# A change to a kernel

A Trainium2 kernel in raw Bass. Each change is traced through the code before it is run; then its result is given, and at the end why.

## The inputs

From the reference program:

~~~python
kernel_name = 'mk_seq_postln_d2_jaxref_r8_99f123'
~~~

The reference program's inputs, by name, type and shape:

~~~text
L0_attn_x: float32 [8, 256, 128]
L0_attn_W_dkv: float32 [128, 32]
L0_attn_W_uk: float32 [32, 512]
L0_attn_W_uv: float32 [32, 512]
L0_attn_W_dq: float32 [128, 64]
L0_attn_W_uq: float32 [64, 512]
L0_attn_W_qr: float32 [64, 256]
L0_attn_W_kr: float32 [128, 32]
L0_attn_W_out: float32 [512, 128]
L0_attn_idx_wq: float32 [128, 256]
L0_attn_idx_wk: float32 [128, 64]
L0_attn_idx_w: float32 [4]
L0_attn_raw_delta: float32 [16]
L0_ffn_Wr: float32 [128, 8]
L0_ffn_br: float32 [8]
L0_ffn_W1: float32 [8, 128, 512]
L0_ffn_W2: float32 [8, 512, 128]
L1_attn_A: float32 [128, 16, 16]
L1_attn_Bp: float32 [128, 16]
L1_attn_Cp: float32 [128, 16]
L1_attn_Dp: float32 [128]
L1_attn_Wg: float32 [128, 128]
L1_attn_bg: float32 [128]
L1_attn_gamma: float32 [128]
L1_attn_beta: float32 [128]
L1_ffn_enc_W: float32 [128, 256]
L1_ffn_enc_b: float32 [256]
L1_ffn_s2c_W: float32 [256, 64]
L1_ffn_s2c_b: float32 [64]
L1_ffn_rW1: float32 [64, 64]
L1_ffn_rb1: float32 [64]
L1_ffn_rW2: float32 [64, 8]
L1_ffn_rb2: float32 [8]
L1_ffn_We1: float32 [8, 64, 128]
L1_ffn_be1: float32 [8, 128]
L1_ffn_We2: float32 [8, 128, 64]
L1_ffn_be2: float32 [8, 64]
L1_ffn_c2s_W: float32 [64, 256]
L1_ffn_c2s_b: float32 [256]
L1_ffn_dec_W: float32 [256, 128]
L1_ffn_dec_b: float32 [128]
L1_ffn_ln_g: float32 [128]
L1_ffn_ln_b: float32 [128]
~~~

## The kernel

This version passes the check below. Parts that the changes do not touch are left out, as marked.

~~~python
from contextlib import ExitStack
import numpy as np
import concourse.bass as bass
from concourse import mybir
F32 = mybir.dt.float32
BF16 = mybir.dt.bfloat16
U32 = mybir.dt.uint32
I32 = mybir.dt.int32
ALU = mybir.AluOpType
ACT = mybir.ActivationFunctionType
AX = mybir.AxisListType.X
B, L, D = 8, 256, 128
NT = B * L // 128
NH = 8
SCALE = 96.0 ** -0.5
BIG = 1.0e30
LOW = -3.0e38
class Tok:
    def __init__(self, queue):
        self.queue, self.used, self.value = queue, False, 0
    def target(self):
        return self.queue.sem, self.value
class Group:
    def __init__(self, sem):
        self.sem, self.count, self.used = sem, 0, False
    def target(self):
        return self.sem, 16 * self.count
class Queue:
    def __init__(self, sem, chained):
        self.sem, self.items, self.chained, self.last = sem, [], chained, None
    def __call__(self, fn, *waits):
        tok = Tok(self)
        if self.chained:
            waits += (self.last,) if self.last else ()
            self.last = tok
        for w in waits:
            w.used = True
        self.items.append((waits, fn, tok))
        return tok
    def dma(self, group, fn, *waits):
        for w in waits:
            w.used = True
        group.count += 1
        self.items.append((waits, fn, group))
        return group
    def hold(self, *waits):
        for w in waits:
            w.used = True
        self.items.append((waits, None, None))
    def count(self):
        n = 0
        for _, _, tok in self.items:
            if isinstance(tok, Tok) and tok.used:
                n += 1
                tok.value = n
    def write(self, eng):
        reached = {}
        for waits, fn, tok in self.items:
            for w in waits:
                sem, value = w.target()
                if reached.get(id(sem), 0) < value:
                    eng.wait_ge(sem, value)
                    reached[id(sem)] = value
            if fn is None:
                continue
            ins = fn(eng)
            if isinstance(tok, Group):
                ins.then_inc(tok.sem, 16)
            elif tok.used:
                ins.then_inc(self.sem, 1)
class Banks:
    def __init__(self, banks):
        self.banks, self.free, self.at = banks, [() for _ in banks], 0
    def take(self):
        n = self.at % len(self.banks)
        self.at += 1
        free = self.free[n]
        assert free is not None
        self.free[n] = None
        return n, self.banks[n], free
    def give(self, n, *toks):
        self.free[n] = toks
def constants():
    cols, at = [], {}
    def put(name, a):
        a = np.asarray(a, np.float32).reshape(128, -1)
        start = sum(c.shape[1] for c in cols)
        cols.append(a)
        at[name] = (start, start + a.shape[1])
    p = np.arange(128)
    put("ident", np.eye(128))
    put("d8", p[:, None] % 8 == np.arange(8)[None])
    put("rep", p[:, None] % 8 == p[None] % 8)
    put("iotap", np.stack([p, p + 128], 1))
    put("iota8", np.broadcast_to(np.arange(8), (128, 8)))
    half = 16
# ... lines 97 to 112 left out
    for r in range(4):
        for t0 in ([192 + 16 * r] + ([64 + 16 * r] if r < 2 else [])):
            tok = t0 + 4 * j + tt
            s0 = (t0 // 64 - 1) * 64
            sl = s0 + np.arange(128)
            ok = (sl[None] >= tok[:, None] - 63) & (sl[None] <= tok[:, None])
            col = np.arange(128)
            near = (col[None] // 32 == tt[:, None]) & (col[None] % 32 < tok[:, None] - 63)
# ... lines 121 to 130 left out
CONST, CAT = constants()
PACK = (("Wp", 128), ("Wi", 384), ("WuqT", 256), ("WukT", 128), ("WuvT", 128), ("Wout", 512), ("Wq2", 512), ("wix", 4), ("rd", 17))
PACK_AT, PACK_COLS = {}, 0
# ... lines 134 to 136 left out
def attention(nc, ctx, sem, group, queues, bank, a, c, ident, X0, XT, Y, g_c, g_x0, g_x, stats, load_x):
    PE, S, V, G, SP = queues
    def sb(name, shape, dt=F32):
        return ctx.enter_context(nc.sbuf_tensor(name, shape, dt))
# ... lines 141 to 143 left out
    WP = sb("WP", [128, PACK_COLS])
    def w(name, rows=slice(0, 128)):
        return WP[rows, PACK_AT[name][0]:PACK_AT[name][1]]
    Wp, Wi, Wq2 = w("Wp"), w("Wi"), w("Wq2", slice(0, 64))
    WuqT, WukT, WuvT, Wout = [w(n).rearrange("p (k r) -> p k r", k=4) for n in ("WuqT", "WukT", "WuvT", "Wout")]
    wix, RD = w("wix"), w("rd")
# ... lines 150 to 157 left out
    RT = sb("RT", [128, 2, 2, 2, 16])
    GT = sb("GT", [128, 32])
    t = S(lambda e: e.activation(RD, RD, ACT.Exp, scale=-1.0), g_w)
    t = V(lambda e: e.tensor_scalar(RD, RD, 1.0, None, ALU.add), t)
    t = V(lambda e: e.reciprocal(RD, RD), t)
    t1 = S(lambda e: e.activation(sd[:, :], RD, ACT.Sin, scale=float(np.float32(2 * np.pi)), bias=c("mpi")), t, g_c)
    t2 = S(lambda e: e.activation(cd[:, :], RD, ACT.Sin, scale=float(np.float32(np.pi))), t)
    t = V(lambda e: e.tensor_tensor(cd[:, :], cd[:, :], cd[:, :], ALU.mult), t2)
    t = V(lambda e: e.tensor_scalar(cd[:, :], cd[:, :], -2.0, 1.0, ALU.mult, ALU.add), t)
    rope = c("rope").rearrange("p (k i) -> p k i", i=16)
    t3 = V(lambda e: e.tensor_tensor(ra[:, :, :], rope, cd[:, 0:16].unsqueeze(1).to_broadcast([128, 8, 16]), ALU.mult), t, g_c)
    t4 = V(lambda e: e.tensor_tensor(rb[:, :, :], rope, sd[:, 0:16].unsqueeze(1).to_broadcast([128, 8, 16]), ALU.mult), t1)
    rav = ra[:, :, :].rearrange("p (k f) i -> p k f i", f=2)
    rbv = rb[:, :, :].rearrange("p (k f) i -> p k f i", f=2)
    RTv = RT[:, :, :, :, :].rearrange("p a k f i -> p (a k) f i")
    t5 = V(lambda e: e.tensor_tensor(RTv[:, :, 0, :], rav[:, :, 0, :], rbv[:, :, 1, :], ALU.subtract), t3, t4)
    t_rt = V(lambda e: e.tensor_tensor(RTv[:, :, 1, :], rbv[:, :, 0, :], rav[:, :, 1, :], ALU.add), t3, t4)
    t = V(lambda e: e.tensor_scalar(GT[:, :], c("h1"), cd[:, 16:17], None, ALU.mult), t)
    t = V(lambda e: e.tensor_tensor(GT[:, :], GT[:, :], c("h3"), ALU.add), t)
    t_gt = V(lambda e: e.scalar_tensor_tensor(out=GT[:, :], in0=c("h2"), scalar=sd[:, 16:17], in1=GT[:, :],
                                              op0=ALU.mult, op1=ALU.add), t)
    for f in range(2):
        r = slice(64 * f, 64 * f + 64)
        n, bk, free = pring.take()
        for k in range(4):
# ... lines 183 to 188 left out
    for f in range(2):
        r = slice(64 * f, 64 * f + 64)
        n, bk, free = pring.take()
        for k in range(4):
# ... lines 193 to 199 left out
    QT = sb("QT", [128, 2, NH * 512])
# ... lines 201 to 203 left out
    AB = sb("AB", [128, 4, 288])
    M = sb("M", [128, 4, 288])
    SRC = sb("SRC", [128, 4, 64])
    RS = sb("RS", [128, 4, 64])
# ... lines 208 to 216 left out
    Kf = sb("Kf", [128, 2, 128])
    RL = sb("RL", [128, 4, 192])
    I1 = sb("I1", [128, 3, 192])
    V8 = sb("V8", [128, 3, 32])
    IX = sb("IX", [128, 3, 32], U32)
    IXb = sb("IXb", [128, 3, 32], BF16)
    KL = sb("KL", [128, 2, 512])
    KF = sb("KF", [128, 2, 2, 32])
    KG = sb("KG", [128, 2, 4, 3, 128], BF16)
    CK = sb("CK", [128, 2, 4, 32])
    CM = sb("CM", [128, 2, 2, 32])
    BC = sb("BC", [128, 2, 6144], BF16)
    NB = 5
    OH = sb("OH", [128, NB, 512], BF16)
    OH2 = sb("OH2", [64, NB, 512], BF16)
    Gs = sb("Gs", [128, NB, 512])
    Vg = sb("Vg", [128, NB, 4, 32])
    P = sb("P", [128, NB, 288])
    mx = sb("mx", [128, NB, 4])
    PT = sb("PT", [128, NB, 384])
    pcT = sb("pcT", [128, 2, 2, 128])
    idxd = nc.dram_tensor("idxd", [B, 192 * 32], BF16, kind="Internal").ap()
    G(lambda e: e.memset(Kt[:, :, :], 0.0))
    t_zero = G(lambda e: e.memset(Kf[:, :, :], 0.0))
    ready, far, ended = {}, {}, {}
    def prepare(p):
        q = p % 2
        before = ended.get(("prepare", p - 1), ()) + ended.get(("attend", 2 * p - 3), ())
        for queue in (PE, S, V, G, SP):
            queue.hold(*before)
        xs = slice(512 * p, 512 * p + 512)
        def project(w, rows, dst, eng):
            n, bk, free = pring.take()
            t = PE(lambda e: e.matmul(bk[0:rows, :], w, XT[:, xs], start=True, stop=True), g_x[p], g_w, *free)
            if eng is S:
                t = S(lambda e: e.activation(dst, bk[0:rows, :], ACT.Copy), t)
            else:
                t = V(lambda e: e.tensor_copy(dst, bk[0:rows, :]), t)
            pring.give(n, t)
            return t
# ... lines 257 to 261 left out
        def best(k, rows_of, width, mask):
            banks = []
            m = 128 if width == 192 else 64
            for f in range(2):
                n, bk, free = pring.take()
                r = slice(64 * f, 64 * f + 64)
                first = (t_ki, t_q0, t_q1) + free
                for g in range(2):
                    for o, b in rows_of:
                        tq = 256 * b + m
                        t = PE(lambda e, r=r, g=g, o=o, b=b, tq=tq, bk=bk: e.matmul(
                            bk[o:o + m, g * width:g * width + width], qiT[r, g, tq:tq + m],
                            kiT[r, 256 * b:256 * b + width], start=True, stop=True), *first)
                        first = ()
                t = S(lambda e, f=f, bk=bk: e.activation(
                    RL[:, f:4:2, 0:width], bk[:, 0:2 * width].rearrange("p (h s) -> p h s", h=2), ACT.Relu), t, *used_rl)
                pring.give(n, t)
                banks.append(t)
            I = I1[:, k, 0:width]
            t = V(lambda e: e.scalar_tensor_tensor(out=I, in0=RL[:, 0, 0:width], scalar=wix[:, 0:1], in1=mask,
                                                   op0=ALU.mult, op1=ALU.add), *banks)
            for h in range(1, 4):
                t = V(lambda e, h=h: e.scalar_tensor_tensor(out=I, in0=RL[:, h, 0:width], scalar=wix[:, h:h + 1], in1=I,
                                                            op0=ALU.mult, op1=ALU.add), t)
            used_rl[:] = [t]
            yield
            for r in range(4):
                v8 = V8[:, k, 8 * r:8 * r + 8]
                t = V(lambda e, v8=v8: e.max(v8, I), t)
                t = V(lambda e, v8=v8, r=r: e.max_index(IX[:, k, 8 * r:8 * r + 8], v8, I), t)
                if r < 3:
                    t = V(lambda e, v8=v8: e.match_replace(I, v8, I, LOW), t)
                if r == 1:
                    yield
# ... lines 296 to 301 left out
        def keep(o):
            b = 2 * p + o
            SP.dma(g_i[o], lambda e: e.dma_start(idxd[b, 2048:6144].rearrange("(t k) -> t k", k=32), IXb[:, o, :]), t_i[o])
            SP.dma(g_i[o], lambda e: e.dma_start(idxd[b, 0:2048].rearrange("(t k) -> t k", k=32),
                                                 IXb[64 * o:64 * o + 64, 2, :]), t_i[2])
            far[b] = g_i[o]
            if b == 0:
                spread(0)
# ... lines 310 to 313 left out
        n, bk, free = pring.take()
# ... lines 315 to 322 left out
        S(lambda e, bk=bk: e.activation(CM[:, q, :, :], bk[:, 256:320].rearrange("p (o f) -> p o f", o=2), ACT.Copy), t)
# ... lines 324 to 331 left out
        for i in range(4):
            n, bk, free = pring.take()
            t = PE(lambda e, i=i, bk=bk: e.matmul(bk[:, :], cqT[:, 128 * i:128 * i + 128], Wq2, start=True, stop=True),
                   t_cq, t_wabs, *free)
            t_z = S(lambda e, i=i, bk=bk: e.activation(M[:, i, 32:288], bk[:, 256:512], ACT.Copy), t)
            t_qa = V(lambda e, i=i, bk=bk: e.tensor_copy(Qtok[:, i, :, 32:64],
                                                         bk[:, 0:256].rearrange("p (h f) -> p h f", h=NH)), t_z)
# ... lines 339 to 341 left out
        S(lambda e: e.activation(AB[:, :, :], M[:, :, :], ACT.Abs), t_z)
        S(lambda e: e.activation(AB[:, :, :], AB[:, :, :], ACT.Exp, scale=-1.0))
        yield
        t = S(lambda e: e.activation(AB[:, :, :], AB[:, :, :], ACT.Ln, bias=1.0))
        t_m = V(lambda e: e.scalar_tensor_tensor(out=M[:, :, :], in0=M[:, :, :], scalar=0.0, in1=AB[:, :, :],
                                                 op0=ALU.max, op1=ALU.add), t)
        yield
        def part3(k):
            return KG[:, q, :, k, 0:64]
        def both(k):
            return KG[:, q, :, k, :].rearrange("p i (r f) -> p i r f", r=2)
        def twice(s):
            return s.unsqueeze(2).to_broadcast([128, 4, 2, 64])
# ... lines 355 to 362 left out
        for o in range(2):
            mk = M[:, 2 * o:2 * o + 2, 0:32].rearrange("p i (f j) -> p i f j", f=2)
            cs, sn = [RT[:, :, 0, f, :].unsqueeze(2).to_broadcast([128, 2, 2, 16]) for f in range(2)]
            G(lambda e, mk=mk, cs=cs: e.tensor_tensor(ka[:, :, :, :], mk, cs, ALU.mult), t_m, t_rt)
            G(lambda e, mk=mk, sn=sn: e.tensor_tensor(kb[:, :, :, :], mk, sn, ALU.mult))
            G(lambda e, o=o: e.tensor_tensor(Kt[:, 2 * o:2 * o + 2, 96:112], ka[:, :, 0, :], kb[:, :, 1, :], ALU.subtract))
            G(lambda e, o=o: e.tensor_tensor(Kt[:, 2 * o:2 * o + 2, 112:128], kb[:, :, 0, :], ka[:, :, 1, :], ALU.add))
        t_kt = G(lambda e: e.tensor_copy(Kf[:, :, 0:32], Kt[:, 0:4:2, 96:128]))
        n, bk, free = pring.take()
        for i in range(4):
            t = PE(lambda e, i=i, bk=bk: e.transpose(bk[:, 128 * i:128 * i + 128], Kt[:, i, :], ident), t_kt, *free)
        t_kl = S(lambda e, bk=bk: e.activation(KL[:, q, :], bk[:, :], ACT.Copy), t)
        pring.give(n, t_kl)
        n, bk, free = pring.take()
        for o in range(2):
            t = PE(lambda e, o=o, bk=bk: e.transpose(bk[:, 128 * o:128 * o + 128], Kf[:, o, :], ident), *free)
        t_kf = S(lambda e, bk=bk: e.activation(KF[:, q, :, :], bk[:, 0:256].rearrange("p (o s) -> p o s", o=2)[:, :, 64:96], ACT.Copy), t)
        pring.give(n, t_kf)
        yield
        t_qt = {}
        for i in range(4):
            mq = M[:, i, 32:288].rearrange("p (h f j) -> p h f j", h=NH, f=2)
            def tab(k, f, i=i):
                return RT[:, i % 2, k, f, :].unsqueeze(1).unsqueeze(1).to_broadcast([128, NH, 2, 16])
            done = []
            for k in range(2):
                E = V if (k == 0 and i % 2) else G
                x_a, x_b = (pa, pb) if E is G else (qa, qbuf)
                E(lambda e, mq=mq, k=k, tab=tab, x_a=x_a: e.tensor_tensor(x_a[:, :, :, :], mq, tab(k, 0), ALU.mult), t_m, t_rt)
                E(lambda e, mq=mq, k=k, tab=tab, x_b=x_b: e.tensor_tensor(x_b[:, :, :, :], mq, tab(k, 1), ALU.mult))
                at = 96 if k else 0
                E(lambda e, i=i, at=at, x_a=x_a, x_b=x_b: e.tensor_tensor(Qtok[:, i, :, at:at + 16], x_a[:, :, 0, :], x_b[:, :, 1, :], ALU.subtract))
                t = E(lambda e, i=i, at=at, x_a=x_a, x_b=x_b: e.tensor_tensor(Qtok[:, i, :, at + 16:at + 32], x_b[:, :, 0, :], x_a[:, :, 1, :], ALU.add))
                if k == 0:
                    E(lambda e, i=i, x_a=x_a, x_b=x_b: e.tensor_tensor(Qtok[:, i, :, 64:80], x_b[:, :, 0, :], x_a[:, :, 1, :], ALU.add))
                    t = E(lambda e, i=i, x_a=x_a, x_b=x_b: e.tensor_tensor(Qtok[:, i, :, 80:96], x_b[:, :, 1, :], x_a[:, :, 0, :], ALU.subtract))
                done.append(t)
            yield
            for f in range(2):
                n, bk, free = pring.take()
                for h in range(4):
                    t = PE(lambda e, i=i, f=f, h=h, bk=bk: e.transpose(bk[:, 128 * h:128 * h + 128], Qtok[:, i, 4 * f + h, :], ident),
                           *(free + tuple(done) + (t_qa,) if h == 0 else ()))
                dst = QT[:, q, :].rearrange("p (g h t) -> p h g t", h=NH, t=4)[:, 4 * f:4 * f + 4, 32 * i:32 * i + 32, :]
                src = bk[:, :].rearrange("p (h g t) -> p h g t", h=4, t=4)
                t_qt[i, f] = S(lambda e, dst=dst, src=src: e.activation(dst, src, ACT.Copy), t)
                pring.give(n, t_qt[i, f])
            ready[p, i] = (t_qt[i, 0], t_qt[i, 1], t_kl, t_kf, t_kg, t_ck)
            yield
        ended["prepare", p] = (t, t_qt[3, 1], t_kg, t_kt, g_i[0], g_i[1]) + tuple(done)
    g_b = [group(f"g_b{b}") for b in range(B)]
    slot, state = {}, {}
    def spread(b):
        SP.dma(g_b[b], lambda e: e.dma_start(BC[:, b % 2, :], idxd[b, :].partition_broadcast(128)), far[b],
               *ended.get(("onehot", b - 2), ()))
    def old(name, k, *keys):
        return tuple(slot[name, k % NB, key] for key in keys if (name, k % NB, key) in slot)
    def one_hot(b, r, k):
        t0 = 16 * r
        if t0 < 64:
            return
        cols = slice((t0 - 64) * 32, (t0 - 64) * 32 + 512)
        t = V(lambda e: e.tensor_scalar(OH[:, k % NB, :], BC[:, b % 2, cols], c("iotap")[:, 0:1], None, ALU.is_equal),
              g_b[b], *old("OH", k, "pe"))
        if t0 >= 192:
            t = V(lambda e: e.tensor_scalar(OH2[:, k % NB, :], BC[0:64, b % 2, cols], c("iotap", slice(0, 64))[:, 1:2], None,
                                            ALU.is_equal))
        state["OH", b, r] = t
        if r == 15:
            ended["onehot", b] = (t,)
    def gather(b, r, k):
        t0, o, q = 16 * r, b % 2, (b // 2) % 2
        if t0 < 64:
            return
        n, bk, free = ring.take()
        two = t0 >= 192
        first = (state["OH", b, r],) + ready[b // 2, 2 * o + r // 8] + free
        for f in range(3):
            t = PE(lambda e, f=f: e.matmul(bk[:, :], KG[:, q, 2 * o, f, :], OH[:, k % NB, :], start=(f == 0),
                                           stop=(f == 2 and not two)), *(first if f == 0 else ()))
        if two:
            for f in range(3):
                t = PE(lambda e, f=f: e.matmul(bk[:, :], KG[0:64, q, 2 * o + 1, f, :], OH2[:, k % NB, :], start=False,
                                               stop=(f == 2)))
        slot["OH", k % NB, "pe"] = t
        t = V(lambda e: e.tensor_tensor(Gs[:, k % NB, :].rearrange("p (t k) -> p t k", k=32),
                                        bk[:, :].rearrange("p (t k) -> p t k", k=32),
                                        GT[:, :].unsqueeze(1).to_broadcast([128, 16, 32]), ALU.mult), t, t_gt,
              *old("Gs", k, "pe"))
        ring.give(n, t)
        state["Gs", b, r] = t
    def widths(r):
        t0 = 16 * r
        far_, future = t0 >= 64, 64 <= t0 < 96
        return (128 if far_ else 96), far_, future
    def score(b, r, k):
        t0, o, q = 16 * r, b % 2, (b // 2) % 2
        tq = 256 * o + t0
        near, far_, future = widths(r)
        s0 = 256 * o + (max(t0 // 64 - 1, 0)) * 64
        width = near + (128 if far_ else 0) + (32 if future else 0)
        n, bk, free = ring.take()
        rows = QT[:, q, 8 * tq:8 * tq + 128]
        t = PE(lambda e: e.matmul(bk[:, 0:near], rows, KL[:, q, s0:s0 + near], start=True, stop=True),
               *(ready[b // 2, 2 * o + r // 8] + free))
        if far_:
            for j in range(4):
                t = PE(lambda e, j=j: e.matmul(bk[32 * j:32 * j + 32, 128:256], QT[:, q, 8 * tq + 32 * j:8 * tq + 32 * j + 32],
                                               Gs[:, k % NB, 128 * j:128 * j + 128], start=True, stop=True),
                       *((state["Gs", b, r],) if j == 0 else ()))
            if future:
                t = PE(lambda e: e.matmul(bk[:, 256:288], rows, KF[:, q, o, :], start=True, stop=True))
        waits = (t,) + old("P", k, "pe")
        Pr, m = P[:, k % NB, 0:width], mx[:, k % NB, :]
        if far_:
            mask = c(f"mask{t0 if future else r % 4}")
            t = V(lambda e: e.tensor_tensor_reduce(out=Pr, in0=bk[:, 0:width], in1=mask, scale=1.0, scalar=LOW, op0=ALU.add,
                                                   op1=ALU.max, accum_out=m[:, 0:1]), *waits)
            src = Pr
        else:
            t = V(lambda e: e.tensor_reduce(m[:, 0:1], bk[:, 0:width], AX, ALU.max), *waits)
            src = bk[:, 0:width]
        t2 = V(lambda e: e.tensor_scalar(m[:, 1:2], m[:, 0:1], -SCALE, None, ALU.mult), t)
        t3 = S(lambda e: e.activation(Pr, src, ACT.Exp, scale=SCALE, bias=m[:, 1:2], accum_out=m[:, 2:3]), t2)
        ring.give(n, t if far_ else t3)
        state["E", b, r] = t3
    def values_turned(b, r, k):
        if not widths(r)[1]:
            return
        n, bk, free = ring.take()
        for j in range(4):
            t = PE(lambda e, j=j: e.transpose(bk[:, 32 * j:32 * j + 32], Gs[32:64, k % NB, 128 * j:128 * j + 128],
                                              ident[32:64, 32:64]), *((state["Gs", b, r],) + free if j == 0 else ()))
        slot["Gs", k % NB, "pe"] = t
        t = S(lambda e: e.activation(Vg[:, k % NB, :, :], bk[:, 0:128].rearrange("p (j f) -> p j f", j=4), ACT.Copy), t,
              *old("PT", k, "pe"))
        ring.give(n, t)
        state["Vg", b, r] = t
    def scale_rows(b, r, k):
        near, far_, future = widths(r)
        width = near + (128 if far_ else 0) + (32 if future else 0)
        Pr, m = P[:, k % NB, 0:width], mx[:, k % NB, :]
        V(lambda e: e.reciprocal(m[:, 3:4], m[:, 2:3]), state["E", b, r])
        state["P", b, r] = V(lambda e: e.tensor_scalar(Pr, Pr, m[:, 3:4], None, ALU.mult))
    def turn(b, r, k):
        near, far_, future = widths(r)
        n, bk, free = ring.take()
        t = PE(lambda e: e.transpose(bk[0:near, 0:128], P[:, k % NB, 0:near], ident), state["P", b, r], *free)
        if far_:
            t = PE(lambda e: e.transpose(bk[:, 128:256], P[:, k % NB, 128:256], ident))
        if future:
            t = PE(lambda e: e.transpose(bk[0:32, 256:384], P[:, k % NB, 256:288], ident))
        slot["P", k % NB, "pe"] = t
        waits = (t,) + old("PT", k, "pe")
        if far_:
            t = S(lambda e: e.activation(PT[:, k % NB, 0:256], bk[:, 0:256], ACT.Copy), *waits)
            if future:
                t = S(lambda e: e.activation(PT[0:32, k % NB, 256:384], bk[0:32, 256:384], ACT.Copy))
        else:
            t = S(lambda e: e.activation(PT[0:near, k % NB, 0:128], bk[0:near, 0:128], ACT.Copy), *waits)
        ring.give(n, t)
        state["PT", b, r] = t
    def value(b, r, k):
        o, q = b % 2, (b // 2) % 2
        near, far_, future = widths(r)
        if r % 4 == 0:
            state["pc"] = pcring.take()
        n, bk, free = state["pc"]
        i = r // 4
        v = CK[0:near, q, 2 * o, :] if i < 2 else CM[:, q, o, :] if i == 2 else CK[:, q, 2 * o + 1, :]
        if i == 3:
            v = CK[:, q, 2 * o + 1, :]
        col = 128 * (r % 4)
        t = PE(lambda e: e.matmul(bk[0:32, col:col + 128], v, PT[0:near, k % NB, 0:128], start=True, stop=not far_),
               state["PT", b, r], *(free if r % 4 == 0 else ()))
        if far_:
            for j in range(4):
                t = PE(lambda e, j=j: e.matmul(bk[0:32, col + 32 * j:col + 32 * j + 32], Vg[:, k % NB, j, :],
                                               PT[:, k % NB, 128 + 32 * j:160 + 32 * j], start=False,
                                               stop=(j == 3 and not future)),
                       *((state["Vg", b, r],) if j == 0 else ()))
        if future:
            t = PE(lambda e: e.matmul(bk[0:32, col:col + 128], CM[0:32, q, o, :], PT[0:32, k % NB, 256:384], start=False,
                                      stop=True))
        slot["PT", k % NB, "pe"] = t
        if r % 4 == 3:
            f, s = r // 8, (r // 4) % 2
            for x in range(4):
                t2 = V(lambda e, x=x: e.tensor_copy(
                    pcT[32 * x:32 * x + 32, f, :, 64 * s:64 * s + 64].rearrange("p h (g t) -> p h g t", t=4),
                    bk[0:32, :].rearrange("p (g h t) -> p h g t", h=NH, t=4)[:, x:NH:4, :, :]), t,
                    *ended.get(("out", f), ()))
            pcring.give(n, t2)
            state["pcT"] = t2
    def project_out(b, f):
        i = 2 * b + f
        n, bk, free = pring.take()
        for h in range(2):
            t = PE(lambda e, h=h: e.matmul(bk[:, 0:128], pcT[:, f, h, :], Wvo[:, h, :], start=(h == 0), stop=(h == 1)),
                   *((state["pcT"], t_wvo) + free if h == 0 else ()))
        ended["out", f] = (t,)
        t = V(lambda e: e.tensor_tensor(Y[:, i, :], bk[:, 0:128], X0[:, i, :], ALU.add), t, g_x0)
        pring.give(n, t)
        t = stats(i, t)
        if f == 1:
            ended["attend", b] = (ended["out", 0][0], ended["out", 1][0], t)
        return t
    for _ in prepare(0):
        pass
    steps = [(b, r) for b in range(B) for r in range(16)]
    STAGES = ((0, one_hot), (1, gather), (2, score), (2, values_turned), (3, scale_rows), (3, turn), (4, value))
    LAST = 4
    preparing = None
    for k in range(len(steps) + LAST + 1):
        for lag, stage in sorted(STAGES, key=lambda s: -s[0]):
            if 0 <= k - lag < len(steps):
                b, r = steps[k - lag]
                if stage is one_hot and r == 0 and b < B - 1 and b % 2 == 0:
                    spread(b + 1)
                if stage is one_hot and r == 0 and b % 2 == 1 and b < B - 1:
                    state["spread"] = b + 1
                stage(b, r, k - lag)
        if k > LAST and (k - LAST - 1) % 8 == 7:
            b, r = steps[k - LAST - 1]
            t = project_out(b, r // 8)
        if k % 32 == LAST + 2 and k // 32 < 3:
            preparing = prepare(k // 32 + 1)
        if preparing is not None:
            if next(preparing, "end") == "end":
                preparing = None
        if state.get("spread") is not None and state["spread"] in far:
            spread(state["spread"])
            state["spread"] = None
    return t
def experts(nc, ctx, sem, group, queues, bank, a, c, ident, X0, XT, Y, transposed, stats):
    PE, S, V, G, SP = queues
    E, NF = 8, 512
    TS = NT + E - 1
    def sb(name, shape, dt=F32):
        return ctx.enter_context(nc.sbuf_tensor(name, shape, dt))
# ... lines 603 to 609 left out
    before = sb("before", [128, 128], BF16)
# ... lines 611 to 628 left out
    NB = 3
    Xs = sb("Xs", [128, NB, 128])
    XsT = sb("XsT", [128, NB, 128])
    H = sb("H", [128, NB, NF])
    HT = sb("HT", [128, NB, 4, 128])
    Ys = sb("Ys", [128, NB, 128])
    Yg = sb("Yg", [128, NT, 128])
    xs_d = nc.dram_tensor("xs_d", [TS * 128, 128], F32, kind="Internal").ap()
    ys_d = nc.dram_tensor("ys_d", [TS * 128, 128], F32, kind="Internal").ap()
# ... lines 638 to 658 left out
    n, bk, free = ring.take()
    for i in range(NT):
        PE(lambda e, i=i, bk=bk: e.matmul(bk[:, E * i:E * i + E], one[0:1, :], br[:, :], start=True, stop=False),
           *((t_xt, g_r, t_one) + free if i == 0 else ()))
# ... lines 663 to 666 left out
        V(lambda e, i=i: e.max(top[:, i, :], route[:, i, :]), t)
        V(lambda e, i=i: e.max_index(topi[:, i, :], top[:, i, :], route[:, i, :]))
# ... lines 669 to 672 left out
    n, bk, free = ring.take()
    hots = hotb[:, :, :].rearrange("p i e -> p (i e)")
    PE(lambda e, bk=bk: e.matmul(bk[:, 0:128], before[:, :], hots, start=True, stop=False), t_hot, t_one, *free)
# ... lines 676 to 679 left out
    n, bk, free = ring.take()
# ... lines 681 to 695 left out
        G.dma(g_s, lambda e, i=i: e.indirect_dma_start(xs_d, bass.IndirectOffsetOnAxis(posu[:, i:i + 1], 0), X0[:, i, :], None),
              t_pos, g_z)
# ... lines 698 to 706 left out
    def load(k):
        SP.dma(g_ld[k], lambda e: e.dma_start(Xs[:, k % NB, :], xs_d[128 * k:128 * k + 128, :]), g_s,
               *([st["x", k - NB]] if k >= NB else []))
    def first(k):
        n, bk, free = ring.take()
# ... lines 712 to 715 left out
        n, bk2, free = ring.take()
        def mm(e):
            at[k] = e.value_load(tei[0:1, k:k + 1], min_val=0, max_val=(E - 1) * NF)
            return e.matmul(bk2[:, :], XsT[:, k % NB, :], W1[:, bass.ds(at[k], NF)], start=True, stop=True)
# ... lines 720 to 723 left out
    def second(k):
        n, bk, free = ring.take()
        for f in range(4):
            t = PE(lambda e, f=f: e.transpose(bk[:, 128 * f:128 * f + 128], H[:, k % NB, 128 * f:128 * f + 128], ident),
                   *((st["g", k],) + free if f == 0 else ()))
        st["ht", k] = t
        t = V(lambda e: e.tensor_copy(HT[:, k % NB, :, :], bk[:, :].rearrange("p (f t) -> p f t", f=4)), t,
              *([st["y", k - NB]] if k >= NB else []))
        ring.give(n, t)
        st["hts", k] = t
    def third(k):
        n, bk, free = ring.take()
        for f in range(4):
            t = PE(lambda e, f=f: e.matmul(bk[:, 0:128], HT[:, k % NB, f, :], W2[:, bass.ds(at[k] + 128 * f, 128)],
                                           start=(f == 0), stop=(f == 3)), *((st["hts", k], g_2) + free if f == 0 else ()))
        st["y", k] = t
        t = S(lambda e: e.activation(Ys[:, k % NB, :], bk[:, 0:128], ACT.Copy), t, *([g_st[k - NB]] if k >= NB else []))
        ring.give(n, t)
        SP.dma(g_st[k], lambda e: e.dma_start(ys_d[128 * k:128 * k + 128, :], Ys[:, k % NB, :]), t)
# ... lines 743 to 751 left out
        G.dma(g_g, lambda e, i=i: e.indirect_dma_start(Yg[:, i, :], None, ys_d, bass.IndirectOffsetOnAxis(posu[:, i:i + 1], 0)),
              *g_st)
# ... lines 754 to 758 left out
def scan(nc, ctx, sem, group, queues, bank, a, c, ident, X0, XT, Y, transposed, stats, normalise, mv):
    PE, S, V, G, SP = queues
    ring = Banks(bank[0:8])
    def sb(name, shape, dt=F32):
        return ctx.enter_context(nc.sbuf_tensor(name, shape, dt))
# ... lines 764 to 768 left out
    SC = sb("SC", [128, 304])
    Af = SC[:, 0:256].rearrange("p (g m) -> p g m", g=16)
    Bc, Cc, Dr = SC[:, 256:272], SC[:, 272:288], SC[:, 288:304]
    PA = [sb(f"PA{k}", [128, 16, 128]) for k in range(4)]
    PB = [sb(f"PB{k}", [128, 16, 128]) for k in range(2)]
# ... lines 774 to 778 left out
    BX = sb("BX", [128, 16, 128])
# ... lines 780 to 782 left out
    GA = sb("GA", [128, 2048])
    U = sb("U", [128, 16, 128])
    XP = sb("XP", [128, NT, 128])
    xg_d = nc.dram_tensor("xg_d", [128, 16, 128], F32, kind="Internal").ap()
    y_d = nc.dram_tensor("y_d", [128, 16, 128], F32, kind="Internal").ap()
# ... lines 788 to 795 left out
    n, bk, free = ring.take()
# ... lines 797 to 799 left out
    XG = GA
    for p in range(4):
        n, bk, free = ring.take()
# ... lines 803 to 816 left out
        n, bk, free = ring.take()
# ... lines 818 to 822 left out
    t_xp = G(lambda e: e.tensor_tensor(XP[:, :, :], XP[:, :, :], bet[:, :].unsqueeze(1).to_broadcast([128, NT, 128]), ALU.add), t_xp, g_w)
    def spread(eng, dst, src, *waits):
        return eng(lambda e: e.tensor_tensor(dst[:, :, :].rearrange("p g (i d) -> p g i d", d=8),
                                             src[:, :, :].unsqueeze(3).to_broadcast([128, 16, 16, 8]),
                                             c("d8").unsqueeze(1).unsqueeze(1).to_broadcast([128, 16, 16, 8]), ALU.mult), *waits)
    def turn_all(dst, src, *waits):
        for k in range(4):
# ... lines 830 to 833 left out
            E = S if k % 2 else V
# ... lines 835 to 841 left out
    def product(dst, lhs, rhs, *waits):
# ... lines 843 to 853 left out
        return ts, tv
    def columns(dst, lhs, src, k, m, *waits):
        n, bk, free = ring.take()
        for g in range(16):
            t = PE(lambda e, g=g: e.matmul(bk[:, m * g:m * g + m], lhs[:, g, :], src(g, m), start=True, stop=True), *(waits + free))
        t = V(lambda e: e.tensor_copy(dst[:, :, k:k + m], bk[:, 0:16 * m].rearrange("p (g m) -> p g m", g=16)), t)
        ring.give(n, t)
        return t
# ... lines 862 to 892 left out
    n, bk, free = ring.take()
# ... lines 894 to 898 left out
    t2 = G(lambda e: e.memset(Hk[:, 0:15, :], 0.0))
# ... lines 900 to 903 left out
    ES = BX
# ... lines 905 to 907 left out
        n, bk, free = ring.take()
# ... lines 909 to 914 left out
    def state_out(k):
        n, bk = taken[k]
        dst, src = ES[:, 4 * k:4 * k + 4, :], bk[:, :].rearrange("p (g q) -> p g q", g=4)
        if k % 2:
            return S(lambda e: e.activation(dst, src, ACT.Copy), got[k], *t_win)
        return V(lambda e: e.tensor_copy(dst, src), got[k], *t_win)
# ... lines 921 to 935 left out
    YC = PB[0]
    for k in range(4):
        n, bk, free = ring.take()
# ... lines 939 to 944 left out
        dst, src = YC[:, 4 * k:4 * k + 4, :], bk[:, :].rearrange("p (g q) -> p g q", g=4)
# ... lines 946 to 953 left out
    YT = GA
    SP.dma(g_y, lambda e: e.dma_start(YT[:, :].rearrange("p (i q) -> p i q", i=16), y_d), g_yd)
    for p in range(4):
        n, bk, free = ring.take()
# ... lines 958 to 965 left out
def scaled(V, G, X0, Y, XP, gam, normalise, stats, ts, t_xp):
    normalise(Y, 0, NT, ts)
    for p in range(4):
        V(lambda e, p=p: e.tensor_tensor(Y[:, 4 * p:4 * p + 4, :], Y[:, 4 * p:4 * p + 4, :],
                                         gam[:, :].unsqueeze(1).to_broadcast([128, 4, 128]), ALU.mult))
        t = V(lambda e, p=p: e.tensor_tensor(Y[:, 4 * p:4 * p + 4, :], Y[:, 4 * p:4 * p + 4, :], XP[:, 4 * p:4 * p + 4, :], ALU.add), t_xp)
        for i in range(4 * p, 4 * p + 4):
            t = stats(i, t)
    return t
def mixture(nc, ctx, sem, group, queues, bank, a, c, ident, X0, XT, Y, transposed, stats, normalise):
    PE, S, V, G, SP = queues
    E = 8
    def sb(name, shape, dt=F32):
        return ctx.enter_context(nc.sbuf_tensor(name, shape, dt))
# ... lines 980 to 1000 left out
    EN = sb("EN", [128, 2, 512])
    CT = sb("CT", [64, 2048])
    T1 = sb("T1", [64, 2048])
    LG = sb("LG", [128, NT, E])
# ... lines 1005 to 1012 left out
    HE = sb("HE", [128, E, 512])
    PR = sb("PR", [128, 2, 512])
    OF = sb("OF", [128, NT, 64])
    OT = sb("OT", [64, 2, 512])
    SM = sb("SM", [128, 2, 2, 512])
    XB = sb("XB", [128, NT, 128])
    g_w = [group(f"g_m{k}") for k in range(3)]
    def load(k, dst, src):
        SP.dma(g_w[k], lambda e: e.dma_start(dst, src))
    def col(s):
        return s.rearrange("(p o) -> p o", o=1)
    def row(s):
        return s.rearrange("(o n) -> o n", o=1)
# ... lines 1026 to 1054 left out
        n, bk, free = ring.take()
# ... lines 1056 to 1059 left out
        n, bk, free = ring.take()
# ... lines 1061 to 1067 left out
    def wide(s, k=E):
        return s.unsqueeze(2).to_broadcast([128, NT, k])
# ... lines 1070 to 1076 left out
        V(lambda e, i=i: e.max(top[:, i, :], LG[:, i, :]))
        V(lambda e, i=i: e.max_index(topi[:, i, :], top[:, i, :], LG[:, i, :]))
# ... lines 1079 to 1085 left out
        V(lambda e, k=k, dst=dst: e.tensor_tensor(dst[:, :, :], iota, wide(tf[:, :, k]), ALU.is_equal))
        V(lambda e, k=k, dst=dst: e.tensor_tensor(dst[:, :, :], dst[:, :, :], wide(w2[:, :, k]), ALU.mult))
# ... lines 1088 to 1114 left out
        n, bk, free = ring.take()
# ... lines 1116 to 1126 left out
        n, bk, free = ring.take()
# ... lines 1128 to 1137 left out
def program(nc, x, a, f0, a1, f1, const, out):
    with ExitStack() as ctx:
        def sb(name, shape, dt=F32):
            return ctx.enter_context(nc.sbuf_tensor(name, shape, dt))
        def sem(name):
            return ctx.enter_context(nc.semaphore(name))
        def group(name):
            return Group(sem(name))
        PE, S, V, G, SP = [Queue(sem(n), n in ("s_act", "s_dve", "s_pool"))
                           for n in ("s_pe", "s_act", "s_dve", "s_pool", "s_sp")]
        bank = [ctx.enter_context(nc.psum_tensor(f"bank{i}", [128, 512], F32)) for i in range(8)]
        C = sb("C", [128, CONST.shape[1]])
        def c(name, rows=slice(0, 128)):
            return C[rows, CAT[name][0]:CAT[name][1]]
        ident = c("ident")
        X0 = sb("X0", [128, NT, D])
        Y = sb("Y", [128, NT, D])
        XT = sb("XT", [128, NT * 128])
# ... lines 1156 to 1161 left out
        for p in range(4):
            SP.dma(g_x[p], lambda e, p=p: e.dma_start(XT[:, 512 * p:512 * p + 512], a["xT"][:, 512 * p:512 * p + 512]))
        def transposed(ring, src, p, *waits):
            n, bk, free = ring.take()
            for i in range(4):
                t = PE(lambda e, i=i: e.transpose(bk[:, i * 128:i * 128 + 128], src[:, 4 * p + i, :], ident),
                       *((free + waits) if i == 0 else ()))
            t = S(lambda e: e.activation(XT[:, p * 512:p * 512 + 512], bk[:, :], ACT.Copy), t)
            ring.give(n, t)
            return t
        def stats(i, *waits):
            t = V(lambda e: e.bn_stats(st6[:, i, :], Y[:, i, :]), *waits)
            return V(lambda e: e.bn_aggr(mv[:, i, :], st6[:, i, :]), t)
        def normalise(dst, lo, hi, *waits):
            t = S(lambda e: e.activation(rstd[:, lo:hi], mv[:, lo:hi, 1], ACT.Sqrt, bias=c("eps")), *waits)
            t = r = V(lambda e: e.reciprocal(rstd[:, lo:hi], rstd[:, lo:hi]), t)
            for i in range(lo, hi):
                t = V(lambda e, i=i: e.tensor_scalar(dst[:, i, :], Y[:, i, :], mv[:, i, 0:1], rstd[:, i:i + 1],
                                                     ALU.subtract, ALU.mult), r)
            return t
        def fence():
            ends = [q.items[-1][2] for q in (PE, S, V, G)]
            for q in (PE, S, V, G, SP):
                q.hold(*ends)
        def load_x():
            SP.dma(g_x0, lambda e: e.dma_start(X0[:, :, :], x.rearrange("b (h p) d -> p (b h) d", p=128)))
# ... lines 1188 to 1211 left out
        def _(eng):
            PE.write(eng)
        @block.scalar
        def _(eng):
            S.write(eng)
        @block.vector
        def _(eng):
            V.write(eng)
        @block.gpsimd
        def _(eng):
            G.write(eng)
        @block.sync
        def _(eng):
            SP.write(eng)
NAMES = ['L0_attn_x', 'L0_attn_W_dkv', 'L0_attn_W_uk', 'L0_attn_W_uv', 'L0_attn_W_dq', 'L0_attn_W_uq', 'L0_attn_W_qr', 'L0_attn_W_kr', 'L0_attn_W_out', 'L0_attn_idx_wq', 'L0_attn_idx_wk', 'L0_attn_idx_w', 'L0_attn_raw_delta', 'L0_ffn_Wr', 'L0_ffn_br', 'L0_ffn_W1', 'L0_ffn_W2', 'L1_attn_A', 'L1_attn_Bp', 'L1_attn_Cp', 'L1_attn_Dp', 'L1_attn_Wg', 'L1_attn_bg', 'L1_attn_gamma', 'L1_attn_beta', 'L1_ffn_enc_W', 'L1_ffn_enc_b', 'L1_ffn_s2c_W', 'L1_ffn_s2c_b', 'L1_ffn_rW1', 'L1_ffn_rb1', 'L1_ffn_rW2', 'L1_ffn_rb2', 'L1_ffn_We1', 'L1_ffn_be1', 'L1_ffn_We2', 'L1_ffn_be2', 'L1_ffn_c2s_W', 'L1_ffn_c2s_b', 'L1_ffn_dec_W', 'L1_ffn_dec_b', 'L1_ffn_ln_g', 'L1_ffn_ln_b']
def kernel(**inputs):
# ... lines 1228 to 1231 left out
    for name in NAMES:
        v = np.ascontiguousarray(inputs[name])
        arrays[name] = v
        aps[name] = nc.dram_tensor(name, v.shape, mybir.dt.from_np(v.dtype), kind="ExternalInput").ap()
    arrays["shape_constants"] = CONST
    const = nc.dram_tensor("shape_constants", CONST.shape, F32, kind="ExternalInput").ap()
    out = nc.dram_tensor("result", (B, L, D), F32, kind="ExternalOutput").ap()
    def part(prefix):
        return {n[len(prefix):]: aps[n] for n in NAMES if n.startswith(prefix)}
    def lay(name, v):
        arrays[name] = v = np.ascontiguousarray(v)
        return nc.dram_tensor(name, v.shape, F32, kind="ExternalInput").ap()
    def by_state(v):
        v = v.reshape((16, 8) + v.shape[1:])
        return v.transpose((2, 1, 0) + tuple(range(3, v.ndim))).reshape(128, -1)
    def block(v, k):
        return v.reshape(k, 128, -1).transpose(1, 0, 2).reshape(128, -1)
    a0 = {n[8:]: np.asarray(inputs[n]) for n in NAMES if n.startswith("L0_attn_")}
    heads = {"Wp": np.concatenate([a0["W_dq"], a0["W_dkv"], a0["W_kr"]], 1),
# ... lines 1251 to 1255 left out
             "rd": np.concatenate([np.broadcast_to(a0["raw_delta"], (128, 16)), np.tile(a0["raw_delta"], 8)[:, None]], 1)}
# ... lines 1257 to 1269 left out
~~~

## The check

Each version is built for the chip and then run in the instruction-level simulator with its race detector on. The run must end, and the outputs must be finite and agree with the reference within bounds. A version can fail by a data race, a semaphore race, a deadlock, NaN or inf, wrong values, a read of memory that it has not written, or a refusal by the build. The simulator fills memory that was never written with NaN and refuses most reads of bytes that still belong to an earlier tile. The race detector takes semaphore waits and drains, with what follows from them, as order. Queue order serves between TensorE's matmuls and transposes, except in the row-tile case below; on another engine it does not order a compute instruction's write after an earlier compute instruction's read, whatever the distance. It also counts as data races, when nothing orders them, two engines on one PSUM bank and 32-partition quadrant, reads included; two matmuls from different row tiles of one tiling mode into one bank and quadrant; and two Pool instructions in which different Q7 cores both read or both write the same 16 partitions, the cores being counted from each operand's start partition. A wait on an engine's compute instruction covers its earlier compute instructions. Most reads of SBUF or PSUM bytes last written under another tensor's name are refused, padding included.

## Change 1, to the kernel above

~~~diff
--- before.py
+++ after.py
@@ -32,6 +32,14 @@
         tok = Tok(self)
         if self.chained:
             waits += (self.last,) if self.last else ()
+            self.last = tok
+        for w in waits:
+            w.used = True
+        self.items.append((waits, fn, tok))
+        return tok
+    def free(self, fn, *waits):
+        tok = Tok(self)
+        if self.chained:
             self.last = tok
         for w in waits:
             w.used = True
@@ -226,14 +234,14 @@
     CK = sb("CK", [128, 2, 4, 32])
     CM = sb("CM", [128, 2, 2, 32])
     BC = sb("BC", [128, 2, 6144], BF16)
-    NB = 5
-    OH = sb("OH", [128, NB, 512], BF16)
-    OH2 = sb("OH2", [64, NB, 512], BF16)
-    Gs = sb("Gs", [128, NB, 512])
-    Vg = sb("Vg", [128, NB, 4, 32])
-    P = sb("P", [128, NB, 288])
-    mx = sb("mx", [128, NB, 4])
-    PT = sb("PT", [128, NB, 384])
+    SLOTS = {"OH": 3, "Gs": 4, "Vg": 5, "P": 4, "PT": 3}
+    OH = sb("OH", [128, SLOTS["OH"], 512], BF16)
+    OH2 = sb("OH2", [64, SLOTS["OH"], 512], BF16)
+    Gs = sb("Gs", [128, SLOTS["Gs"], 512])
+    Vg = sb("Vg", [128, SLOTS["Vg"], 4, 32])
+    P = sb("P", [128, SLOTS["P"], 288])
+    mx = sb("mx", [128, SLOTS["P"], 4])
+    PT = sb("PT", [128, SLOTS["PT"], 384])
     pcT = sb("pcT", [128, 2, 2, 128])
     idxd = nc.dram_tensor("idxd", [B, 192 * 32], BF16, kind="Internal").ap()
     G(lambda e: e.memset(Kt[:, :, :], 0.0))
@@ -416,16 +424,17 @@
         SP.dma(g_b[b], lambda e: e.dma_start(BC[:, b % 2, :], idxd[b, :].partition_broadcast(128)), far[b],
                *ended.get(("onehot", b - 2), ()))
     def old(name, k, *keys):
-        return tuple(slot[name, k % NB, key] for key in keys if (name, k % NB, key) in slot)
+        k %= SLOTS[name]
+        return tuple(slot[name, k, key] for key in keys if (name, k, key) in slot)
     def one_hot(b, r, k):
         t0 = 16 * r
         if t0 < 64:
             return
         cols = slice((t0 - 64) * 32, (t0 - 64) * 32 + 512)
-        t = V(lambda e: e.tensor_scalar(OH[:, k % NB, :], BC[:, b % 2, cols], c("iotap")[:, 0:1], None, ALU.is_equal),
+        t = V.free(lambda e: e.tensor_scalar(OH[:, k % SLOTS["OH"], :], BC[:, b % 2, cols], c("iotap")[:, 0:1], None, ALU.is_equal),
               g_b[b], *old("OH", k, "pe"))
         if t0 >= 192:
-            t = V(lambda e: e.tensor_scalar(OH2[:, k % NB, :], BC[0:64, b % 2, cols], c("iotap", slice(0, 64))[:, 1:2], None,
+            t = V.free(lambda e: e.tensor_scalar(OH2[:, k % SLOTS["OH"], :], BC[0:64, b % 2, cols], c("iotap", slice(0, 64))[:, 1:2], None,
                                             ALU.is_equal))
         state["OH", b, r] = t
         if r == 15:
@@ -438,14 +447,14 @@
         two = t0 >= 192
         first = (state["OH", b, r],) + ready[b // 2, 2 * o + r // 8] + free
         for f in range(3):
-            t = PE(lambda e, f=f: e.matmul(bk[:, :], KG[:, q, 2 * o, f, :], OH[:, k % NB, :], start=(f == 0),
+            t = PE(lambda e, f=f: e.matmul(bk[:, :], KG[:, q, 2 * o, f, :], OH[:, k % SLOTS["OH"], :], start=(f == 0),
                                            stop=(f == 2 and not two)), *(first if f == 0 else ()))
         if two:
             for f in range(3):
-                t = PE(lambda e, f=f: e.matmul(bk[:, :], KG[0:64, q, 2 * o + 1, f, :], OH2[:, k % NB, :], start=False,
+                t = PE(lambda e, f=f: e.matmul(bk[:, :], KG[0:64, q, 2 * o + 1, f, :], OH2[:, k % SLOTS["OH"], :], start=False,
                                                stop=(f == 2)))
-        slot["OH", k % NB, "pe"] = t
-        t = V(lambda e: e.tensor_tensor(Gs[:, k % NB, :].rearrange("p (t k) -> p t k", k=32),
+        slot["OH", k % SLOTS["OH"], "pe"] = t
+        t = V.free(lambda e: e.tensor_tensor(Gs[:, k % SLOTS["Gs"], :].rearrange("p (t k) -> p t k", k=32),
                                         bk[:, :].rearrange("p (t k) -> p t k", k=32),
                                         GT[:, :].unsqueeze(1).to_broadcast([128, 16, 32]), ALU.mult), t, t_gt,
               *old("Gs", k, "pe"))
@@ -468,22 +477,22 @@
         if far_:
             for j in range(4):
                 t = PE(lambda e, j=j: e.matmul(bk[32 * j:32 * j + 32, 128:256], QT[:, q, 8 * tq + 32 * j:8 * tq + 32 * j + 32],
-                                               Gs[:, k % NB, 128 * j:128 * j + 128], start=True, stop=True),
+                                               Gs[:, k % SLOTS["Gs"], 128 * j:128 * j + 128], start=True, stop=True),
                        *((state["Gs", b, r],) if j == 0 else ()))
             if future:
                 t = PE(lambda e: e.matmul(bk[:, 256:288], rows, KF[:, q, o, :], start=True, stop=True))
         waits = (t,) + old("P", k, "pe")
-        Pr, m = P[:, k % NB, 0:width], mx[:, k % NB, :]
+        Pr, m = P[:, k % SLOTS["P"], 0:width], mx[:, k % SLOTS["P"], :]
         if far_:
             mask = c(f"mask{t0 if future else r % 4}")
-            t = V(lambda e: e.tensor_tensor_reduce(out=Pr, in0=bk[:, 0:width], in1=mask, scale=1.0, scalar=LOW, op0=ALU.add,
+            t = V.free(lambda e: e.tensor_tensor_reduce(out=Pr, in0=bk[:, 0:width], in1=mask, scale=1.0, scalar=LOW, op0=ALU.add,
                                                    op1=ALU.max, accum_out=m[:, 0:1]), *waits)
             src = Pr
         else:
-            t = V(lambda e: e.tensor_reduce(m[:, 0:1], bk[:, 0:width], AX, ALU.max), *waits)
+            t = V.free(lambda e: e.tensor_reduce(m[:, 0:1], bk[:, 0:width], AX, ALU.max), *waits)
             src = bk[:, 0:width]
-        t2 = V(lambda e: e.tensor_scalar(m[:, 1:2], m[:, 0:1], -SCALE, None, ALU.mult), t)
-        t3 = S(lambda e: e.activation(Pr, src, ACT.Exp, scale=SCALE, bias=m[:, 1:2], accum_out=m[:, 2:3]), t2)
+        t2 = V.free(lambda e: e.tensor_scalar(m[:, 1:2], m[:, 0:1], -SCALE, None, ALU.mult), t)
+        t3 = S.free(lambda e: e.activation(Pr, src, ACT.Exp, scale=SCALE, bias=m[:, 1:2], accum_out=m[:, 2:3]), t2)
         ring.give(n, t if far_ else t3)
         state["E", b, r] = t3
     def values_turned(b, r, k):
@@ -491,35 +500,35 @@
             return
         n, bk, free = ring.take()
         for j in range(4):
-            t = PE(lambda e, j=j: e.transpose(bk[:, 32 * j:32 * j + 32], Gs[32:64, k % NB, 128 * j:128 * j + 128],
+            t = PE(lambda e, j=j: e.transpose(bk[:, 32 * j:32 * j + 32], Gs[32:64, k % SLOTS["Gs"], 128 * j:128 * j + 128],
                                               ident[32:64, 32:64]), *((state["Gs", b, r],) + free if j == 0 else ()))
-        slot["Gs", k % NB, "pe"] = t
-        t = S(lambda e: e.activation(Vg[:, k % NB, :, :], bk[:, 0:128].rearrange("p (j f) -> p j f", j=4), ACT.Copy), t,
-              *old("PT", k, "pe"))
+        slot["Gs", k % SLOTS["Gs"], "pe"] = t
+        t = S.free(lambda e: e.activation(Vg[:, k % SLOTS["Vg"], :, :], bk[:, 0:128].rearrange("p (j f) -> p j f", j=4), ACT.Copy), t,
+              *old("Vg", k, "pe"))
         ring.give(n, t)
         state["Vg", b, r] = t
     def scale_rows(b, r, k):
         near, far_, future = widths(r)
         width = near + (128 if far_ else 0) + (32 if future else 0)
-        Pr, m = P[:, k % NB, 0:width], mx[:, k % NB, :]
-        V(lambda e: e.reciprocal(m[:, 3:4], m[:, 2:3]), state["E", b, r])
-        state["P", b, r] = V(lambda e: e.tensor_scalar(Pr, Pr, m[:, 3:4], None, ALU.mult))
+        Pr, m = P[:, k % SLOTS["P"], 0:width], mx[:, k % SLOTS["P"], :]
+        V.free(lambda e: e.reciprocal(m[:, 3:4], m[:, 2:3]), state["E", b, r])
+        state["P", b, r] = V.free(lambda e: e.tensor_scalar(Pr, Pr, m[:, 3:4], None, ALU.mult))
     def turn(b, r, k):
         near, far_, future = widths(r)
         n, bk, free = ring.take()
-        t = PE(lambda e: e.transpose(bk[0:near, 0:128], P[:, k % NB, 0:near], ident), state["P", b, r], *free)
+        t = PE(lambda e: e.transpose(bk[0:near, 0:128], P[:, k % SLOTS["P"], 0:near], ident), state["P", b, r], *free)
         if far_:
-            t = PE(lambda e: e.transpose(bk[:, 128:256], P[:, k % NB, 128:256], ident))
+            t = PE(lambda e: e.transpose(bk[:, 128:256], P[:, k % SLOTS["P"], 128:256], ident))
         if future:
-            t = PE(lambda e: e.transpose(bk[0:32, 256:384], P[:, k % NB, 256:288], ident))
-        slot["P", k % NB, "pe"] = t
+            t = PE(lambda e: e.transpose(bk[0:32, 256:384], P[:, k % SLOTS["P"], 256:288], ident))
+        slot["P", k % SLOTS["P"], "pe"] = t
         waits = (t,) + old("PT", k, "pe")
         if far_:
-            t = S(lambda e: e.activation(PT[:, k % NB, 0:256], bk[:, 0:256], ACT.Copy), *waits)
+            t = S.free(lambda e: e.activation(PT[:, k % SLOTS["PT"], 0:256], bk[:, 0:256], ACT.Copy), *waits)
             if future:
-                t = S(lambda e: e.activation(PT[0:32, k % NB, 256:384], bk[0:32, 256:384], ACT.Copy))
+                t = S.free(lambda e: e.activation(PT[0:32, k % SLOTS["PT"], 256:384], bk[0:32, 256:384], ACT.Copy))
         else:
-            t = S(lambda e: e.activation(PT[0:near, k % NB, 0:128], bk[0:near, 0:128], ACT.Copy), *waits)
+            t = S.free(lambda e: e.activation(PT[0:near, k % SLOTS["PT"], 0:128], bk[0:near, 0:128], ACT.Copy), *waits)
         ring.give(n, t)
         state["PT", b, r] = t
     def value(b, r, k):
@@ -533,22 +542,22 @@
         if i == 3:
             v = CK[:, q, 2 * o + 1, :]
         col = 128 * (r % 4)
-        t = PE(lambda e: e.matmul(bk[0:32, col:col + 128], v, PT[0:near, k % NB, 0:128], start=True, stop=not far_),
+        t = PE(lambda e: e.matmul(bk[0:32, col:col + 128], v, PT[0:near, k % SLOTS["PT"], 0:128], start=True, stop=not far_),
                state["PT", b, r], *(free if r % 4 == 0 else ()))
         if far_:
             for j in range(4):
-                t = PE(lambda e, j=j: e.matmul(bk[0:32, col + 32 * j:col + 32 * j + 32], Vg[:, k % NB, j, :],
-                                               PT[:, k % NB, 128 + 32 * j:160 + 32 * j], start=False,
+                t = PE(lambda e, j=j: e.matmul(bk[0:32, col + 32 * j:col + 32 * j + 32], Vg[:, k % SLOTS["Vg"], j, :],
+                                               PT[:, k % SLOTS["PT"], 128 + 32 * j:160 + 32 * j], start=False,
                                                stop=(j == 3 and not future)),
                        *((state["Vg", b, r],) if j == 0 else ()))
         if future:
-            t = PE(lambda e: e.matmul(bk[0:32, col:col + 128], CM[0:32, q, o, :], PT[0:32, k % NB, 256:384], start=False,
+            t = PE(lambda e: e.matmul(bk[0:32, col:col + 128], CM[0:32, q, o, :], PT[0:32, k % SLOTS["PT"], 256:384], start=False,
                                       stop=True))
-        slot["PT", k % NB, "pe"] = t
+        slot["PT", k % SLOTS["PT"], "pe"] = slot["Vg", k % SLOTS["Vg"], "pe"] = t
         if r % 4 == 3:
             f, s = r // 8, (r // 4) % 2
             for x in range(4):
-                t2 = V(lambda e, x=x: e.tensor_copy(
+                t2 = V.free(lambda e, x=x: e.tensor_copy(
                     pcT[32 * x:32 * x + 32, f, :, 64 * s:64 * s + 64].rearrange("p h (g t) -> p h g t", t=4),
                     bk[0:32, :].rearrange("p (g h t) -> p h g t", h=NH, t=4)[:, x:NH:4, :, :]), t,
                     *ended.get(("out", f), ()))
@@ -570,8 +579,8 @@
     for _ in prepare(0):
         pass
     steps = [(b, r) for b in range(B) for r in range(16)]
-    STAGES = ((0, one_hot), (1, gather), (2, score), (2, values_turned), (3, scale_rows), (3, turn), (4, value))
-    LAST = 4
+    STAGES = ((0, one_hot), (1, gather), (3, score), (3, values_turned), (4, scale_rows), (5, turn), (6, value))
+    LAST = 6
     preparing = None
     for k in range(len(steps) + LAST + 1):
         for lag, stage in sorted(STAGES, key=lambda s: -s[0]):
~~~

### Trace

1. The hunks, in the diff's order.
 - `Queue.free` is added. It sets `self.last = tok` but does not add the old `self.last` to `waits`.
 - `NB = 5` becomes `SLOTS`: OH and OH2 3, Gs 4, Vg 5, P and mx 4, PT 3.
 - `old` reduces `k` by `SLOTS[name]`.
 - `one_hot`, `gather` and `score` index by the new counts, and their Vector and Scalar work goes through `free`.
 - `values_turned` waits on a new `Vg` key. `scale_rows` uses `free` twice. `turn` and `value` follow the new indices, and `value` records both `PT` and `Vg`. The `pcT` copies use `free`.
 - Lags become 0, 1, 3, 3, 4, 5, 6, and `LAST` is 6.

2. OH, 3 slots. `one_hot(k)` is issued at trip k and carries `*old("OH", k, "pe")`, the token of `gather(k-3)`, issued at trip k-2. For k=7 (r=7, slot 1) the previous user is step 4, whose gather was at trip 5. The first far step is k=4, so early slots have no token and no earlier reader. OH2 has no wait of its own, but the OH instruction before it on the same queue does, and `gather` sets the token after its OH2 matmuls. The sequencer stops at that wait before reaching OH2. The last trip is alike: step 127 in slot 1 waits on gather 124. OH holds.

3. Is OH read early by TensorE? `state["OH", b, r] = t` holds the later of the two tokens, and a wait on it covers the earlier instruction. `gather` puts it in `first`. Closed.

4. Gs, 4 slots. `gather(k)` at trip k+1 waits on `values_turned(k-4)`, issued at trip k-1. The score matmuls of k-4 also read Gs, at the same trip but earlier on TensorE, since sorting by lag is stable and `score` precedes `values_turned`. The token covers them. With step 20 (b=1, r=4) in slot 0, step 16 was a near step and wrote no Gs, so the token is that of step 12, its last reader. Closed.

5. Vg, 5 slots, PT, 3 slots. `values_turned(k)` at trip k+3 waits on `value(k-5)`, issued at trip k+1. `turn(k)` at trip k+5 waits on `value(k-3)`, issued at trip k+3. Both tokens exist by then, and `slot["PT", ...] = slot["Vg", ...] = t` takes the last matmul. A near step stores a Vg key without reading Vg; that token is later on TensorE than any real reader, so it is still safe. The second `turn` copy, for `future`, writes disjoint columns 256:384 after the first copy's wait. Closed.

6. P and mx, 4 slots. `score(k)` at trip k+3 waits `old("P", k, "pe")`, the transpose of `turn(k-4)`, issued at trip k+1. That transpose waited on `state["P", b, r]`, the last Vector use of both P and `m[:, 3:4]` in that slot. The Exp's accumulator `m[:, 2:3]` was read by the reciprocal before that. So reuse of the slot is ordered through TensorE.

7. Does the longer pipeline break a trip relation? `project_out` for step 31 is at k=38, and `prepare(2)` starts at k=40, since `k % 32 == LAST + 2` is 8. `ended["attend", 1]` thus exists; for p=3 it is 70 before 72. `ready[1, 0]` is needed by `score` of step 32 at k=35, after calls at k=8 to 34, which is 27 calls. The printed yields before it number 6 in three `best` runs plus 4, so 10; lines left out may add some. No printed line exhausts 27.

8. PSUM rings. Each stage takes and gives a bank within itself, except `pcring`, taken at `r % 4 == 0` and given at `r % 4 == 3` by `t2`, the last of four copies. In `score` a far bank is given after the reduce and a near one after the Exp, its last reader. Every next user starts with `free`. The order of banks changes with the stages, but tokens travel with the banks. Closed.

9. Now the removed chaining, instruction by instruction. In `score`, the reduction writes `m[:, 0:1]`; the scaling by `-SCALE` reads it and passes `t`, so its Vector wait is explicit. The Exp passes `t2`. The Gs multiply passes `t` and `t_gt`. The `pcT` copies write four disjoint partition groups, each waiting on the last matmul and, where present, on `ended["out", f]`.

10. `scale_rows`: `V.free(lambda e: e.reciprocal(m[:, 3:4], m[:, 2:3]), state["E", b, r])`, then `V.free(lambda e: e.tensor_scalar(Pr, Pr, m[:, 3:4], None, ALU.mult))` with no waits at all. Who orders the write of `m[:, 3:4]` before its read as a pointer scalar? The old `V(...)` added `self.last`, the reciprocal's token. `free` does not. The wait on `state["E"]` orders the Scalar Exp before both, not the reciprocal before the scaling.

11. Could anything else stand between the two? They are consecutive items in `V.items`; `write` emits a wait only from an item's own `waits`, which is empty here. The reciprocal's token has been overwritten as `self.last` by the next `free`, and nothing else marks it `used`, so it does not even increment the semaphore. There is no drain.

12. Does Vector queue order suffice? The Trainium skill's page "VectorE: DVE Perf Modes" says the pipeline drain does not make a same-engine read after write safe, and gives a [P,1] statistic used as the next op's per-partition scalar operand as read stale in every trial. That is this pair. The check's order comes from waits and drains, with queue order granted to TensorE. So write and read of `mx[:, k % 4, 3:4]` are unordered. It first occurs for step 0 at trip 4 and repeats for all 128 steps.

13. Weighing. Slot reuse in OH, Gs, Vg, P and PT closes with its tokens, no cycle shows, and every `then_inc` still comes from one queue in order. The reciprocal and the row scaling are the fault, present on every schedule. Stale scalars could also give bad values, but the race detector is expected to report the unordered access first. The forecast is a data race on `mx`.

Verdict before the run: it fails with a data race (chance of passing: 5 in 100).

### Result

The version failed with a data race.

~~~text
RaceCondition: Single-core race (core 0)
READ(mx) without proper synchronization with prior op WRITE(mx) which is DVE instruction #97, but this READ is only synchronized with DVE instructions through #96.
Prior Instruction I-7047 : DVE Reciprocal wait:S[s_act]>=32 out=[dt.float32@mx_set+3:[[16, 128], [1, 1]]] in=[dt.float32@mx_set+2:[[16, 128], [1, 1]]] 
Current Instruction I-7048 : DVE TensorScalarPtr out=[dt.float32@P_set:[[1152, 128], [1, 96]]] in=[dt.float32@P_set:[[1152, 128], [1, 96]], dt.float32@mx_set+3:[[16, 128], [1, 1]]] op0=AluOpType.mult reverse0=False op1=AluOpType.bypass reverse1=False apply_transpose=False is_tensor_scalar_addr=False is_scalar_tensor_tensor=False is_tensor_tensor_scan=False negate_second_output=False  update:S[s_dve]++1
~~~

## Trying a fix

Steps 10 to 12 found it: DVE instruction #97, I-7047, is the reciprocal writing `mx_set+3`; I-7048 is the row scaling reading that scalar, synchronized only through #96. The scaling must wait on the reciprocal's token. The same-engine pair on `m[:, 0:1]` through `free`, in `score`, already passes `t`.

~~~diff
--- before.py
+++ after.py
@@ -512,6 +512,6 @@
         width = near + (128 if far_ else 0) + (32 if future else 0)
         Pr, m = P[:, k % SLOTS["P"], 0:width], mx[:, k % SLOTS["P"], :]
-        V.free(lambda e: e.reciprocal(m[:, 3:4], m[:, 2:3]), state["E", b, r])
-        state["P", b, r] = V.free(lambda e: e.tensor_scalar(Pr, Pr, m[:, 3:4], None, ALU.mult))
+        t = V.free(lambda e: e.reciprocal(m[:, 3:4], m[:, 2:3]), state["E", b, r])
+        state["P", b, r] = V.free(lambda e: e.tensor_scalar(Pr, Pr, m[:, 3:4], None, ALU.mult), t)
     def turn(b, r, k):
         near, far_, future = widths(r)
~~~

The reciprocal's token becomes used, so it increments `s_dve`, and the scaling waits for that value. The producer stands earlier on the same queue, so the wait adds no cycle, and `count` renumbers all targets. No memory is added. The other `free` calls carry their waits or follow one on their queue, and slot reuse goes through TensorE tokens. What remains is a second race hidden by the first, perhaps in a left-out line; that seems unlikely. Chance of passing: 86 in 100.

The patched version passed the check.

The pass confirms that the missing wait was the fault and that this check finds no second one behind it; the patched version was not run on a chip. The patch cures it, giving up only the unordered start of the row scaling after the reciprocal; every slot, lag and other `free` stays. The forecast's "`count` renumbers all targets" is too wide: only `s_dve` values from the first reciprocal on change.

## Why change 1 failed

The rule comes from the message and from the Trainium skill's VectorE page: the drain does not make a same-engine read after write safe, so, in this check, a scalar operand written just before must be ordered after its writer by a wait or a drain. Before the change, `waits += (self.last,) if self.last else ()` supplied that wait for these two lines. By that rule a chip may read this scalar stale too; this kernel was not run on a chip.

The trace in hindsight. Steps 10 to 12 decided it, and the message bears out the unordered pair that they found. Step 12's "That is this pair" is false: the page measured a `tensor_reduce` result and a ScalarE accumulator output as scalar operands, while the writer here is a reciprocal; the page's general rule covers it. These numbers recount correctly: gather 124 for step 127, trips 38 and 40, 70 and 72, 27 calls, 128 steps. Step 7's count of three `best` runs rests on left-out lines. The patched version keeps the new slots and lags, so the simulator accepts the reuse argued in steps 2 to 8.

To carry over. When an edit drops automatic chaining on a queue other than TensorE's, find each instruction that reads what an earlier one of that queue wrote, or writes what an earlier one read or wrote. See that a wait or a drain, directly or through another engine, orders the two. A [P,1] result read by the next instruction as its scalar is the case met here.
